# A change to a kernel

A Trainium2 kernel in raw Bass. Each change is traced through the code before it is run; then its result is given, and at the end why.

## The inputs

From the reference program:

~~~python
kernel_name = 'mk_perceiver_d1_seqx_r2_f82b91'
~~~

The reference program's inputs, by name, type and shape:

~~~text
x: float32 [16, 64, 512]
ctx_1024: float32 [16, 1601, 512]
mask_1x1xSxS2_if1: int32 [1, 1, 64, 1601]
L0_xattn_w_q: float32 [512, 512]
L0_xattn_b_q: float32 [512]
L0_xattn_w_k: float32 [512, 512]
L0_xattn_b_k: float32 [512]
L0_xattn_w_v: float32 [512, 512]
L0_xattn_b_v: float32 [512]
L0_xattn_w_o: float32 [512, 512]
L0_xattn_b_o: float32 [512]
L0_attn_wq: float32 [512, 512]
L0_attn_bq: float32 [512]
L0_attn_wk: float32 [512, 512]
L0_attn_bk: float32 [512]
L0_attn_wv: float32 [512, 512]
L0_attn_bv: float32 [512]
L0_attn_wo: float32 [512, 512]
L0_attn_bo: float32 [512]
L0_attn_rot_cos: float32 [2048, 16]
L0_attn_rot_sin: float32 [2048, 16]
L0_ffn_w_gate: float32 [2048, 512]
L0_ffn_w_up: float32 [2048, 512]
L0_ffn_w_down: float32 [512, 2048]
~~~

## The kernel

This version passes the check below. Parts that the changes do not touch are left out, as marked.

~~~python
from contextlib import ExitStack
import numpy as np
import concourse.bass as bass
import concourse.mybir as mybir
P = 128
B, S, D = 16, 64, 512
H, DK = 16, 32
S2 = 1601
FF = 2048
NC = D // DK
FFN_W = FF * D // 128
KC = D // P
ROWS = B * S
RT = ROWS // P
GROUPS = [range(0, RT // 2), range(RT // 2, RT)]
TILE_AT = [2 * (p % 4) + p // 4 for p in range(RT)]
G = D // P
PAIRS = H // 2
CH = -(-S2 // P)
S2P = S2 + S2 % 2
SB = 4
SW = -(-S2P // (2 * SB)) * 2
# ... lines 23 to 27 left out
TILE_OFF = [P * sum(TILE_CHUNKS[:j]) for j in range(TILES)]
TILE_COLS = [min(S2P, TILE_OFF[j] + P * TILE_CHUNKS[j]) - TILE_OFF[j] for j in range(TILES)]
# ... lines 30 to 50 left out
BANK = 512
# ... lines 52 to 55 left out
QSCALE = float(DK) ** -0.5
# ... lines 57 to 66 left out
class Ring:
    def __init__(self, banks, engines):
        self.banks, self.engines = banks, engines
    def bank(self, n):
# ... lines 71 to 73 left out
def build(nc, x, ctx, mask, xw_q, xb_q, xw_k, xb_k, xw_v, xb_v, xw_o, xb_o,
          aw_q, ab_q, aw_k, ab_k, aw_v, ab_v, aw_o, ab_o, rot_c, rot_s,
          w_gate, w_up, w_down, out):
    with ExitStack() as whole:
        def sem(name):
            return whole.enter_context(nc.semaphore(name))
        PS = whole.enter_context(nc.psum_tensor("PS", [P, 8, BANK], F32))
# ... lines 81 to 83 left out
        class Area:
            def __init__(self, start, end=size):
                self.at, self.end = start, end
            def put(self, name, shape, dt=F32):
                n = int(np.prod(shape[1:])) * (2 if dt == BF16 else 4)
                t = nc.alloc_sbuf_tensor_at(name, shape, dt, offset=base + self.at)
                self.at += -(-n // 32) * 32
                assert self.at <= self.end, (name, self.at, self.end)
                return t
# ... lines 93 to 95 left out
        featT = fixed.put("featT", [P, KC, ROWS])
# ... lines 97 to 124 left out
        pre = Area(turns_at, after_turns)
        x_n_at = pre.at
        x_n = pre.put("x_n", [P, RT, D])
        x_lo = Area(x_n_at).put("x_lo", [P, RT, KC, P], F32R)
        w_raw_at = [pre.at, pre.at + 4 * KC * D]
        w_raw = [pre.put(f"w_raw{i}", [P, KC, D]) for i in range(2)]
        wq_lo, wq_hi = (Area(at).put(n, [P, KC, D], F32R) for n, at in zip(("wq_lo", "wq_hi"), w_raw_at))
        rest = Area(after_turns)
        x_hi = rest.put("x_hi", [P, RT, KC, P], F32R)
        stat, mv = rest.put("stat", [P, RT, 6]), rest.put("mv", [P, RT, 2])
        rt_ = [rest.put(f"rt{i}", [P, RT]) for i in range(5)]
        two = Area(fixed.at, after_tiles)
        aw_at = two.at
        aw = {n: two.put("aw_" + n, [P, KC, D]) for n in ("xo", "v", "q", "k")}
        bias_at = two.at
        bias_rep = {n: two.put("bias_" + n, [P, D]) for n in ("xo", "v", "o")}
        bq_c, bk_c, bq_s = (two.put(n, [P, NC]) for n in ("bq_c", "bk_c", "bq_s"))
        rc, rs, qgain = (two.put(n, [P, 1]) for n in ("rc", "rs", "qgain"))
        rsq = two.put("rsq", [P, 2])
        st2, mv2 = two.put("st2", [P, RT, 6]), two.put("mv2", [P, RT, 2])
        r2 = [two.put(f"r2_{i}", [P, RT]) for i in range(5)]
        wpart = two.put("wpart", [P, 3, 4])
        wsum, wtot, wmean, wscale = (two.put(n, [P, 3]) for n in ("wsum", "wtot", "wmean", "wscale"))
        ident_b = two.put("ident_b", [P, P], BF16)
        late = Area(two.at)
        aw_out = Area(aw_at).put("aw_out", [P, KC, D])
        v2_at = late.at
        v2 = late.put("v2", [P, 2, B // 2, H // 2, DK + 1])
        vst_at = late.at
        vst = [late.put(f"vst{i}", [P, D]) for i in range(2)]
        h_sb_at = late.at
        h_sb = late.put("h_sb", [P, RT, D])
        q2_at = late.at
        q2 = late.put("q2", [P, ROWS // 4, NC])
        k2_at = late.at
        k2 = late.put("k2", [P, ROWS // 4, NC])
        raw_at = late.at
# ... lines 162 to 177 stand in the diff
            there = Area(v2_at + u * 4 * (B // 2) * (H // 2) * (DK + 1), vst_at)
            oT.append(there.put(f"oT{u}", [P, KC, ROWS // 2]))
            there = Area(k2_at + u * 2 * ROWS // 4 * NC, k2_at + (u + 1) * 2 * ROWS // 4 * NC)
            hqT.append(there.put(f"hqT{u}", [P, KC, ROWS // 2], BF16))
            hq += [there.put(f"hq{p}", [P, D], BF16) for p in GROUPS[u]]
        ffn = Area(raw_at, raw_at + 4 * FFN_W)
        gated = [ffn.put(f"gated{i}", [P, FF]) for i in range(2)]
        gq = [ffn.put(f"gq{i}", [P, FF], BF16) for i in range(2)]
        gqT = [ffn.put(f"gqT{i}", [P, FF // P, P], BF16) for i in range(2)]
# ... lines 187 to 219 left out
        OB = 3
# ... lines 221 to 248 left out
        def split_products(pe, psum, pairs, ready=None):
            n = len(pairs)
            for i, (lh, ll, rh, rl) in enumerate(pairs):
# ... lines 252 to 255 left out
                last = pe.matmul(psum, ll, rh, start=False, stop=(i == n - 1))
            return last
        def pe_fill(pe, b, s, n, first=False, part_ready=None):
# ... lines 259 to 265 left out
            bank = bank_of(s, n)
            if kind == "k":
                g = HG * (1 - s) + i
                gs = slice(g * P, (g + 1) * P)
                mm = split_products(pe, PS[:, bank, 0:TILE_COLS[j]], [
                    (wk_hi[:, k, gs], wk_lo[:, k, gs], c_hi[j][:, k, :], c_lo[j][:, k, :]) for k in range(KC)], part_ready)
            else:
                m = chunk_rows(i)
                cs = slice((i - TILE_C0[j]) * P, (i - TILE_C0[j]) * P + m)
                mm = split_products(pe, PS[0:m, bank, :], [
                    (c_hi[j][:, k, cs], c_lo[j][:, k, cs], wv_hi[:, k, :], wv_lo[:, k, :]) for k in range(KC)])
            mm.then_inc(filled, 1)
        def pe_phase(pe, b, s, fills, rows=None):
# ... lines 279 to 285 left out
            def scores(n):
# ... lines 287 to 296 left out
                for i in range(4):
                    for h in range(HG):
                        rows = slice(DK * i, DK * i + DK)
                        mm = pe.matmul(PS[S * h:S * h + S, i, 0:SW], q_now[rows, s, h, :],
                                       kT[rows, HG * s + h, n * SW:(n + 1) * SW], start=True, stop=True)
                mm.then_inc(qk_done, 1)
            def turn(i):
# ... lines 304 to 309 left out
                for part in range(2):
                    for c in PARTS[part]:
                        for h in range(HG):
                            rows = slice(S * h, S * h + S)
                            at = (c - PARTS[part][0]) * S
                            mm = pe.transpose(PS[:, 2 * part + h, at:at + S], prob[i][rows, c * P:(c + 1) * P],
# ... lines 316 to 318 left out
            def weigh(h):
# ... lines 320 to 328 left out
                for c in range(CH):
                    m = chunk_rows(c)
                    for i in range(4):
                        mm = pe.matmul(PS[DK * i:DK * i + DK, OB, S * h:S * h + S],
# ... lines 333 to 377 left out
        def empty_fill(eng_name, eng, b, s, n, first=False):
# ... lines 379 to 383 left out
            if kind == "k":
# ... lines 385 to 387 left out
                dst, src = kT[:, g, TILE_OFF[j]:TILE_OFF[j] + TILE_COLS[j]], src[:, 0:TILE_COLS[j]]
                if eng_name == "act":
                    ins = eng.activation(dst, src, ACT.Identity, bias=bk_col[:, g:g + 1])
# ... lines 391 to 398 left out
        def split(eng_name, eng, b, j, first=False):
# ... lines 400 to 563 left out
        def empty_pre(name, eng, f):
# ... lines 565 to 569 left out
            if f[0] == "x":
                t = f[1]
                eng.wait_ge(x_hi_ready, t + 1)
                ins = eng.tensor_tensor(x_lo[:, t, :, :], src.rearrange("p (k c) -> p k c", k=KC),
                                        x_hi[:, t, :, :].bitcast(F32), ALU.subtract)
            else:
                _, g, h = f
                dst = featT[:, g, h * BANK:(h + 1) * BANK]
                if name == "act":
                    eng.wait_ge(bias_ready, 1)
                    ins = eng.activation(dst, src, ACT.Identity, scale=-QSCALE, bias=bq_neg[:, g:g + 1])
                else:
                    ins = eng.tensor_scalar(dst, src, bq_col[:, g:g + 1], -QSCALE, ALU.add, ALU.mult)
# ... lines 583 to 591 left out
        def layernorm_scale(dve, tiles, stat, mv, r, step, sqrt_sem):
            before, group = tiles[0], tiles[0] // len(tiles)
# ... lines 594 to 597 left out
            for t in tiles:
                ins = dve.bn_aggr(mv[:, t, :], stat[:, t, :])
            ins.then_inc(step, 1)
            dve.wait_ge(step, n + 1)
            dve.tensor_scalar(r[0][:, ts], mv[:, ts, 1], EPS, None, ALU.add).then_inc(step, 1)
            dve.wait_ge(sqrt_sem, group + 1)
            dve.reciprocal(r[2][:, ts], r[1][:, ts]).then_inc(step, 1)
            dve.wait_ge(step, n + 3)
            dve.tensor_tensor(r[3][:, ts], r[0][:, ts], r[2][:, ts], ALU.mult).then_inc(step, 1)
            dve.wait_ge(step, n + 4)
            dve.tensor_tensor(r[2][:, ts], r[1][:, ts], r[3][:, ts], ALU.add).then_inc(step, 1)
            dve.wait_ge(step, n + 5)
            dve.tensor_scalar(r[3][:, ts], r[2][:, ts], 0.5, None, ALU.mult).then_inc(step, 1)
# ... lines 611 to 613 left out
        def layernorm_sqrt(act, tiles, r, step, sqrt_sem):
            before, group = tiles[0], tiles[0] // len(tiles)
            ts = slice(before, before + len(tiles))
            act.wait_ge(step, before + group * LN_STEPS + len(tiles) + 2)
            act.activation(r[1][:, ts], r[0][:, ts], ACT.Sqrt).then_inc(sqrt_sem, 1)
# ... lines 619 to 624 stand in the diff
        ln2_step, ln2_sqrt, h_ready = sem("ln2_step"), sem("ln2_sqrt"), sem("h_ready")
        ln3_step, ln3_sqrt, h3_ready = sem("ln3_step"), sem("ln3_sqrt"), sem("h3_ready")
        gain_step = sem("gain_step")
        v_stored = [sem(f"v_stored{i}") for i in range(2)]
        terns_of = (tern_gate, tern_up, tern_down)
# ... lines 630 to 634 left out
        raw_loaded = [sem(f"raw_loaded_{n}") for n in ("gate", "up", "down")]
        wpart_ready, wsum_ready, wtot_ready, wmean_step = (
            sem(n) for n in ("wpart_ready", "wsum_ready", "wtot_ready", "wmean_step"))
        w_scaled, w_taken, tern_ready = sem("w_scaled"), sem("w_taken"), sem("tern_ready")
        ident_b_ready = sem("ident_b_ready")
        quant_step, rounded, quantised = (sem(n) for n in ("quant_step", "rounded", "quantised"))
        gquant_step, grounded, gquantised = (sem(n) for n in ("gquant_step", "grounded", "gquantised"))
        stored = sem("stored")
        SMALL_LOADS = [(bias_rep["xo"], xb_o), (bias_rep["v"], ab_v), (bias_rep["o"], ab_o), (bq_c, ab_q),
                       (bk_c, ab_k), (rc, rot_c), (rs, rot_s)]
# ... lines 645 to 657 stand in the diff
        for t in range(RT + 1):
            parts = [[(w, (t, n), e) for w, e in (("gate", "act"), ("up", "dve"))] if t < RT else []
                     for n in range(FF // BANK)]
            TAIL += parts[0] + parts[1] + parts[2]
            if t >= 1:
                TAIL += [("g", (t - 1, n), "act") for n in range(2)]
            TAIL += parts[3]
            if t >= 1:
                TAIL.append(("down", t - 1, "dve"))
            if t == 3:
                TAIL += [("x", p, "act") for p in GROUPS[1]]
        TAIL_ENGINES = [f[2] for f in TAIL]
        TAIL_BANKS = [4 + n % 4 if n < SHARED else 6 + n % 2 if n < ALONE else (n - ALONE) % 8
                      for n in range(len(TAIL))]
        at2 = {f[:2]: n for n, f in enumerate(TAIL)}
        KV_READ = fill_count(B - 1, 0, NF[0] - 1)
        VALUES_READ = fill_count(B - 1, 0, max(n for n in range(NF[0]) if FILLS[0][n][0] == "v"))
        STEPS = 2 * PAIRS
        OCT = H // 2
        def emptied2_by(n):
            e = TAIL_ENGINES[n]
            return emptied2[e], sum(x == e for x in TAIL_ENGINES[:n + 1])
# ... lines 680 to 687 left out
        def fill2(pe, kind, i, half=None):
            n = at2[(kind, i)]
            bank = PS[:, TAIL_BANKS[n], :]
            if half != 1:
                same = [m for m in range(n) if TAIL_BANKS[m] == TAIL_BANKS[n]]
                if same:
                    pe.wait_ge(*emptied2_by(same[-1]))
                elif TAIL_BANKS[n] >= FB0:
                    pe.wait_ge(*emptied_at(B - 1, max(o for o in range(NF[0]) if FB0 + ALL_BANKS[o] == TAIL_BANKS[n])))
            part = range(KC) if half is None else range(2 * half, 2 * half + 2)
            def chunks4(lhs, rhs):
                for k in part:
                    mm = pe.matmul(bank, lhs(k), rhs(k), start=(k == 0), stop=(k == KC - 1))
                return mm
            if kind == "y":
                if i == 0:
                    pe.wait_ge(aw_loaded["xo"], 16)
                if i == RT - 1:
                    pe.wait_ge(o_taken, B * G + 1)
                mm = chunks4(lambda k: featT[:, k, rows_of(i)], lambda k: aw["xo"][:, k, :])
            elif kind == "h":
                pe.wait_ge(h_ready, i + 1)
                for k in range(KC):
                    mm = pe.transpose(bank[:, k * P:(k + 1) * P], h_sb[:, i, k * P:(k + 1) * P], ident[:, :])
# ... lines 712 to 731 stand in the diff
                    pe.wait_ge(o2_taken, STEPS // 2 * (i // 4 + 1))
                for k in range(KC):
                    mm = pe.transpose(bank[:, k * P:(k + 1) * P], o_sb[:, i, k * P:(k + 1) * P], ident[:, :])
            elif kind == "z":
                if i == 0:
                    pe.wait_ge(aw_loaded["o"], 16)
                if i in (GROUPS[0][0], GROUPS[1][0]) and half != 1:
                    pe.wait_ge(*emptied2_by(at2[("o", i + len(GROUPS[0]) - 1)]))
                mm = chunks4(lambda k: oT[i // 4][:, k, half_rows(i)], lambda k: aw_out[:, k, :])
            elif kind == "x":
# ... lines 742 to 744 left out
                for k in range(KC):
                    mm = pe.transpose(bank.bitcast(BF16)[:, k * P:(k + 1) * P], hq[i][:, k * P:(k + 1) * P],
                                      ident_b[:, :])
            elif kind in ("gate", "up"):
# ... lines 749 to 752 left out
                if t in (GROUPS[0][0], GROUPS[1][0]) and m == 0:
                    pe.wait_ge(*emptied2_by(at2[("x", t + len(GROUPS[0]) - 1)]))
                mm = chunks4(lambda k: hqT[t // 4][:, k, half_rows(t)],
                             lambda k: w[:, k * FF + m * BANK:k * FF + (m + 1) * BANK])
            elif kind == "g":
                t, m = i
                pe.wait_ge(gquantised, t + 1)
                for c in range(8):
                    mm = pe.transpose(bank.bitcast(BF16)[:, c * P:(c + 1) * P],
                                      gq[t % 2][:, (8 * m + c) * P:(8 * m + c + 1) * P], ident_b[:, :])
            else:
                if i == 0:
                    pe.wait_ge(tern_ready, 12)
                pe.wait_ge(*emptied2_by(at2[("g", (i, 1))]))
                for c in range(FF // P):
                    mm = pe.matmul(bank, gqT[i % 2][:, c, :], tern_down[:, c * D:(c + 1) * D],
                                   start=(c == 0), stop=(c == FF // P - 1))
            if half != 0:
                mm.then_inc(filled2, 1)
        def pe_tail(pe):
# ... lines 773 to 781 stand in the diff
                        for i in range(2):
                            at = ((2 * u + i) * H + OCT * octet + hh) * 4
                            mm = pe.matmul(PS[S * i:S * i + S, j - j0, hh * S:hh * S + S],
                                           q2[DK * j:DK * j + DK, at:at + 4, :].rearrange("p r c -> p (r c)"),
                                           k2[DK * j:DK * j + DK, at:at + 4, :].rearrange("p r c -> p (r c)"),
                                           start=True, stop=True)
                mm.then_inc(s2_done, 1)
            def self_turn(st):
# ... lines 790 to 793 left out
                for q in range(4):
                    mm = pe.transpose(PS[:, 2 + st % 2, q * P:(q + 1) * P], src[:, q * P:(q + 1) * P], ident[:, :])
                mm.then_inc(turned2, 1)
            def self_weigh(st):
                u, octet, j = place(st)
                pe.wait_ge(pT2_ready, st + 1)
                if st == 0:
                    pe.wait_ge(v2_ones, 1)
                    for n in range(SHARED - 4, SHARED):
                        if TAIL_BANKS[n] in (4, 5):
                            pe.wait_ge(*emptied2_by(n))
                else:
                    pe.wait_ge(o2_taken, st)
                if st in (0, STEPS // 2):
                    pe.wait_ge(v2_loaded[u], 16 * RT)
                for q in range(4):
                    for par in range(2):
                        for i in range(2):
                            keys = slice(S * par, S * par + S)
                            mm = pe.matmul(PS[S * i:S * i + S, 4 + par, q * (DK + 1):(q + 1) * (DK + 1)],
                                           pT2[st % 2][keys, q, S * i:S * i + S],
                                           v2[keys, u, 2 * j + i, 4 * octet + q, :], start=True, stop=True)
                mm.then_inc(pv2_done, 1)
            def attend(u, fills):
                first, last = STEPS // 2 * u, STEPS // 2 * (u + 1) - 1
                self_scores(first // 2)
                fill2(pe, *fills[0], 0)
                for st in range(first, last + 1):
                    if st % 2 and st < last:
                        self_scores(st // 2 + 1)
# ... lines 824 to 847 stand in the diff
                fill2(pe, kind, i)
        def act_empty(act, kind, i):
            n = at2[(kind, i)]
            src = PS[:, TAIL_BANKS[n], :]
            act.wait_ge(filled2, n + 1)
# ... lines 853 to 864 stand in the diff
                    act.wait_ge(pv2_done, STEPS // 2)
                ins = act.activation(oT[i // 4][:, :, half_rows(i)], src.rearrange("p (k c) -> p k c", k=KC), ACT.Copy)
            elif kind == "x":
                ins = act.activation(hqT[i // 4][:, :, half_rows(i)],
                                     src.bitcast(BF16)[:, 0:D].rearrange("p (k c) -> p k c", k=KC), ACT.Copy)
            elif kind == "gate":
                t, m = i
                if t >= 2:
                    act.wait_ge(gquantised, t - 1)
                ins = act.activation(gated[t % 2][:, m * BANK:(m + 1) * BANK], src, ACT.Silu,
                                     scale=dq_gate[:, t:t + 1])
            else:
                t, m = i
                ins = act.activation(gqT[t % 2][:, 8 * m:8 * m + 8, :].rearrange("p c r -> p (c r)"),
                                     src.bitcast(BF16), ACT.Copy)
            ins.then_inc(emptied2["act"], 1)
# ... lines 881 to 889 stand in the diff
                first, last = STEPS // 2 * u, STEPS // 2 * (u + 1) - 1
                for st in range(first, last + 2):
                    if st <= last:
                        act.wait_ge(shifted2, st + 1)
                        act.activation(p2[st % 2][:, :, :], p2[st % 2][:, :, :], ACT.Exp).then_inc(exp2_done, 1)
                    if st > first:
                        t = st - 1
                        act.wait_ge(turned2, t + 1)
                        if t >= 2:
# ... lines 899 to 907 stand in the diff
            layernorm_sqrt(act, GROUPS[1], r2, ln2_step, ln2_sqrt)
            for q in range(4):
# ... lines 910 to 927 stand in the diff
                act_empty(act, "o", p)
            layernorm_sqrt(act, GROUPS[0], r2, ln3_step, ln3_sqrt)
            for p in GROUPS[0]:
                act_empty(act, "x", p)
            layernorm_sqrt(act, GROUPS[1], r2, ln3_step, ln3_sqrt)
            for n in range(at2[("gate", (0, 0))], len(TAIL)):
                if TAIL_ENGINES[n] == "act":
                    act_empty(act, *TAIL[n][:2])
        def pool_tail(pool):
            pool.wait_ge(aw_loaded["small"], SMALLS * 16)
            for t in range(RT):
                pool.wait_ge(x_again[t // 4], 16)
                pool.tensor_tensor(x_res[:, t, :], x_res[:, t, :], bias_rep["xo"][:, :], ALU.add).then_inc(xo_added, 1)
# ... lines 941 to 956 stand in the diff
        def dve_empty(dve, kind, i):
            n = at2[(kind, i)]
            src = PS[:, TAIL_BANKS[n], :]
            if kind == "y":
                dve.wait_ge(xo_added, i + 1)
            if kind == "v" and i >= 2:
                dve.wait_ge(v_stored[i % 2], 16 * (i // 2))
            if kind == "z":
                dve.wait_ge(o_added, i + 1)
            dve.wait_ge(filled2, n + 1)
# ... lines 967 to 976 stand in the diff
        def dve_tail(dve):
            def total_weights(i):
# ... lines 979 to 988 stand in the diff
                dve.wait_ge(w_scaled, 4 * i + q + 1)
                dve.tensor_scalar(terns_of[i][:, part], raw[:, part], -MAGIC, 1.0, ALU.add, ALU.min).then_inc(w_taken, 1)
                dve.wait_ge(w_taken, 4 * i + q + 1)
                dve.tensor_scalar(terns_of[i][:, part], terns_of[i][:, part], -1.0, None,
                                  ALU.max).then_inc(tern_ready, 1)
            def added_rows(first):
                return lambda p: dve.wait_ge(*emptied2_by(at2[(first, p)]))
            def normalise2(tiles):
                layernorm_scale(dve, tiles, st2, mv2, r2, ln2_step, ln2_sqrt)
                for p in tiles:
                    dve.tensor_scalar(h_sb[:, p, :], x_res[:, p, :], mv2[:, p, 0:1], r2[4][:, p:p + 1],
                                      ALU.subtract, ALU.mult).then_inc(h_ready, 1)
            normalise2(GROUPS[0])
            dve_empty(dve, "y", RT - 2)
            dve_empty(dve, "y", RT - 1)
            layernorm_moments(dve, GROUPS[1], added_rows("y"), x_res, st2, ln2_step)
            normalise2(GROUPS[1])
            dve.tensor_tensor(rsq[:, 0:1], rc[:, :], rc[:, :], ALU.mult).then_inc(gain_step, 1)
            dve.tensor_tensor(rsq[:, 1:2], rs[:, :], rs[:, :], ALU.mult).then_inc(gain_step, 1)
            dve.wait_ge(gain_step, 2)
# ... lines 1009 to 1025 stand in the diff
                sums = PS[:, 4:6, 0:4 * (DK + 1)].rearrange("p a (q d) -> p a q d", d=DK + 1)
                rl = rl2[:, st % 2, :].rearrange("p (a q) -> p a q", a=2)
                dve.reciprocal(rl, sums[:, :, :, DK]).then_inc(rl2_ready, 1)
                dve.wait_ge(rl2_ready, st + 1)
                o = o_sb[:, 4 * u + j, OCT * DK * octet:OCT * DK * (octet + 1)].rearrange(
                    "p (q a d) -> p a q d", a=2, d=DK)
                dve.tensor_tensor(o, sums[:, :, :, 0:DK], rl.unsqueeze(3).to_broadcast([P, 2, 4, DK]),
                                  ALU.mult).then_inc(o2_taken, 1)
            def attend(u):
                first, last = STEPS // 2 * u, STEPS // 2 * (u + 1) - 1
                for st in range(first, last + 1):
                    bank = PS[:, st % 2, :].rearrange("p (a k) -> p a k", k=S)
                    dve.wait_ge(s2_done, st // 2 + 1)
                    dve.tensor_reduce(m2[:, st % 2, :], bank, AX.X, ALU.max).then_inc(max2_ready, 1)
                    dve.wait_ge(max2_ready, st + 1)
                    if st >= 2:
                        dve.wait_ge(turned2, st - 1)
                    dve.tensor_tensor(p2[st % 2][:, :, :], bank, m2[:, st % 2, :].unsqueeze(2).to_broadcast([P, 8, S]),
# ... lines 1044 to 1065 stand in the diff
                dve.wait_ge(h3_ready, before + len(tiles))
                dve.tensor_reduce(am[:, ts], h3[:, ts, :], AX.X, ALU.max,
                                  apply_absolute_value=True).then_inc(quant_step, 1)
                dve.wait_ge(quant_step, base + 1)
# ... lines 1070 to 1072 left out
                dve.tensor_scalar(dq[:, ts], am[:, ts], 1.0 / 127.0, None, ALU.mult).then_inc(quant_step, 1)
                dve.wait_ge(quant_step, base + 4)
                dve.tensor_scalar(qs[:, ts], qs[:, ts], 127.0, None, ALU.mult).then_inc(quant_step, 1)
                dve.tensor_scalar(dq_gate[:, ts], dq[:, ts], wmean[:, 0:1], None, ALU.mult).then_inc(quant_step, 1)
                dve.tensor_scalar(dq_up[:, ts], dq[:, ts], wmean[:, 1:2], None, ALU.mult).then_inc(quant_step, 1)
                dve.wait_ge(quant_step, base + 7)
            def normalise3(tiles):
                for p in tiles:
                    dve.tensor_scalar(h3[:, p, :], x_res[:, p, :], mv2[:, p, 0:1], r2[4][:, p:p + 1],
                                      ALU.subtract, ALU.mult).then_inc(h3_ready, 1)
            def quantise(tiles):
                for p in tiles:
                    row = h3[:, p, :]
                    dve.tensor_scalar(row, row, qs[:, p:p + 1], MAGIC, ALU.mult, ALU.add).then_inc(rounded, 1)
                    dve.wait_ge(rounded, p + 1)
                    dve.tensor_scalar(hq[p][:, :], row, -MAGIC, 127.0, ALU.add, ALU.min).then_inc(quantised, 1)
            layernorm_moments(dve, GROUPS[0], added_rows("z"), x_res, st2, ln3_step)
            layernorm_scale(dve, GROUPS[0], st2, mv2, r2, ln3_step, ln3_sqrt)
            normalise3(GROUPS[0])
            row_scales(GROUPS[0])
# ... lines 1093 to 1100 stand in the diff
                kind, t, e = TAIL[n]
                if e != "dve":
                    continue
                src = PS[:, TAIL_BANKS[n], :]
                if kind == "down":
                    dve.wait_ge(filled2, n + 1)
                    dve.scalar_tensor_tensor(out=x_res[:, t, :], in0=src, scalar=dq2[:, t:t + 1],
                                             in1=x_res[:, t, :], op0=ALU.mult, op1=ALU.add).then_inc(emptied2["dve"], 1)
# ... lines 1109 to 1111 left out
                dve.wait_ge(*emptied2_by(at2[("gate", (t, i))]))
                dve.wait_ge(filled2, n + 1)
                dve.scalar_tensor_tensor(out=g, in0=src, scalar=dq_up[:, t:t + 1], in1=g, op0=ALU.mult,
                                         op1=ALU.mult).then_inc(emptied2["dve"], 1)
                if i == FF // BANK - 1:
                    row = gated[t % 2][:, :]
                    dve.wait_ge(*emptied2_by(n))
# ... lines 1119 to 1125 left out
                    dve.tensor_scalar(dq2[:, t:t + 1], am2[:, t:t + 1], wmean[:, 2:3], 1.0 / 127.0, ALU.mult,
                                      ALU.mult).then_inc(gquant_step, 1)
# ... lines 1128 to 1141 left out
        def sync_tail(sp):
            sp.wait_ge(filled, VALUES_READ)
            for name, src in (("xo", xw_o), ("v", aw_v)):
                sp.dma_start(aw[name][:, :, :], src).then_inc(aw_loaded[name], 16)
            sp.wait_ge(filled, KV_READ)
            for dst, src in SMALL_LOADS:
                sp.dma_start(dst[:, :], src).then_inc(aw_loaded["small"], 16)
            x_rows = x.rearrange("(j u p) d -> u p j d", u=2, p=P)
            for u in range(2):
                sp.dma_start(x_res[:, 4 * u:4 * u + 4, :], x_rows[u]).then_inc(x_again[u], 16)
            for name, src in (("q", aw_q), ("k", aw_k)):
                sp.dma_start(aw[name][:, :, :], src).then_inc(aw_loaded[name], 16)
            sp.wait_ge(o_taken, B * G + 1)
            sp.dma_start(raw[:, :], w_gate).then_inc(raw_loaded[0], 16)
            sp.wait_ge(filled2, at2[("y", RT - 1)] + 1)
            sp.dma_start(aw_out[:, :, :], aw_o).then_inc(aw_loaded["o"], 16)
            v_rows = v_scratch.rearrange("(t p) d -> t p d", p=P)
            v_keys = v_scratch.rearrange("r d -> (r d)").rearrange("(j u iq par t d) -> u par t j iq d",
                                                                   j=4, u=2, par=2, t=S, d=DK)
            def load_values(p):
                u, j = p // 4, p % 4
                sp.wait_ge(v_stored[p % 2], 16 * (p // 2 + 1))
                for par in range(2):
                    sp.dma_start(v2[S * par:S * par + S, u, 2 * j:2 * j + 2, :, 0:DK].rearrange("p i q d -> p (i q) d"),
                                 v_keys[u, par, :, j]).then_inc(v2_loaded[u], 16)
            for p in range(RT):
                sp.wait_ge(*emptied2_by(at2[("v", p)]))
                sp.dma_start(v_rows[TILE_AT[p]], vst[p % 2][:, :]).then_inc(v_stored[p % 2], 16)
                if p:
                    load_values(p - 1)
            load_values(RT - 1)
            for i in (1, 2):
                sp.wait_ge(w_taken, 4 * i)
                sp.dma_start(raw[:, :], RAW_WEIGHTS[i]).then_inc(raw_loaded[i], 16)
            out_rows = out.rearrange("(t p) d -> t p d", p=P)
            for t in range(RT):
                sp.wait_ge(*emptied2_by(at2[("down", t)]))
                sp.dma_start(out_rows[TILE_AT[t]], x_res[:, t, :]).then_inc(stored, 16)
            sp.wait_ge(stored, 16 * RT)
        block = whole.enter_context(nc.Block())
        @block.sync
        def _(sp):
            sp.dma_start(w_raw[0][:, 0:2, :], xw_k[:, 0:2, :]).then_inc(w_first, 16)
            cols = slice(TILE_OFF[2], TILE_OFF[2] + TILE_COLS[2])
            sp.dma_start(c_raw[2][:, 0:2, :], ctx[0, :, 0:2, cols]).then_inc(c_first, 16)
            sp.dma_start(w_raw[0][:, 2:4, :], xw_k[:, 2:4, :]).then_inc(w_loaded[0], 16)
            sp.dma_start(c_raw[2][:, 2:4, :], ctx[0, :, 2:4, cols]).then_inc(c_loaded[2], 16)
            for dst, src in ((bk_col, xb_k), (bv_col, xb_v), (bq_col, xb_q)):
                sp.dma_start(dst[:, :], src).then_inc(small_loaded, 16)
            load_tile(sp, 0, 0)
            load_tile(sp, 0, 1)
            sp.dma_start(w_raw[1][:, :, :], xw_v).then_inc(w_loaded[1], 16)
            load_tile(sp, 0, 3)
            sp.dma_start(x_n[:, :, :], x.rearrange("(t p) d -> p t d", p=P)).then_inc(x_loaded, 16)
            sp.wait_ge(w_lo_ready, 2)
            sp.wait_ge(w_hi_ready, 2)
            sp.dma_start(w_raw[0][:, :, :], xw_q).then_inc(w_loaded[0], 16)
            for half in range(2):
                sp.dma_start(nmask[64 * half:64 * half + 64, 0:S2].bitcast(I32), mask).then_inc(mask_loaded, 16)
            for b in range(B - 1):
                for j in TILE_ORDER:
                    sp.wait_ge(filled, fill_count(b, 0, TILE_LAST[j]))
# ... lines 1204 to 1206 left out
        def _(pool):
# ... lines 1208 to 1215 left out
            for i in range(4):
                ins = pool.memset(prob[i][:, S2W:CH * P], 0.0)
# ... lines 1218 to 1220 left out
        def _(act):
# ... lines 1222 to 1266 left out
        def _(dve):
# ... lines 1268 to 1334 left out
        def _(pe):
# ... lines 1336 to 1343 left out
            def turn_rows():
                for t in range(RT):
                    bank = pre_bank(pre_at[("x", t, 0)])
                    pe.wait_ge(x_normed, t + 1)
                    for k in range(KC):
                        mm = pe.transpose(PS[:, bank, k * P:(k + 1) * P], x_n[:, t, k * P:(k + 1) * P], ident[:, :])
                    mm.then_inc(pre_filled, 1)
            def queries(g):
                for h in range(2):
                    bank = pre_bank(pre_at[("q", g, h)])
# ... lines 1354 to 1360 left out
                    mm = split_products(pe, PS[:, bank, :].rearrange("p (t c) -> p t c", c=P), [
# ... lines 1362 to 1426 left out
~~~

## The check

Each version is built for the chip and then run in the instruction-level simulator with its race detector on. The run must end, and the outputs must be finite and agree with the reference within bounds. A version can fail by a data race, a semaphore race, a deadlock, NaN or inf, wrong values, a read of memory that it has not written, or a refusal by the build. The simulator fills memory that was never written with NaN and refuses most reads of bytes that still belong to an earlier tile. The race detector takes semaphore waits and drains, with what follows from them, as order. Queue order serves between TensorE's matmuls and transposes, except in the row-tile case below; on another engine it does not order a compute instruction's write after an earlier compute instruction's read, whatever the distance. It also counts as data races, when nothing orders them, two engines on one PSUM bank and 32-partition quadrant, reads included; two matmuls from different row tiles of one tiling mode into one bank and quadrant; and two Pool instructions in which different Q7 cores both read or both write the same 16 partitions, the cores being counted from each operand's start partition. A wait on an engine's compute instruction covers its earlier compute instructions. Most reads of SBUF or PSUM bytes last written under another tensor's name are refused, padding included.

## Change 1, to the kernel above

~~~diff
--- before.py
+++ after.py
@@ -162,16 +162,17 @@
         raw = late.put("raw", [P, FFN_W])
         tern_gate = late.put("tern_gate", [P, FFN_W], BF16)
         o_sb = late.put("o_sb", [P, RT, D])
+        m2, rl2 = (late.put(n, [P, 2, 8]) for n in ("m2", "rl2"))
+        ones = late.put("ones", [P, P])
         p2 = [Area(bias_at + i * 4 * D).put(f"p2_{i}", [P, 8, S]) for i in range(2)]
         over_v = Area(aw_at + 4 * KC * D, aw_at + 4 * KC * D * 2)
-        pT2 = [over_v.put(f"pT2_{i}", [P, 4, P]) for i in range(2)]
-        m2, rl2 = (over_v.put(n, [P, 2, 8]) for n in ("m2", "rl2"))
+        last_quarter = Area(aw_at + 4 * KC * D * 4 - 2 * FF, aw_at + 4 * KC * D * 4)
+        pT2 = [last_quarter.put(f"pT2_{i}", [P, 4, P]) for i in range(2)]
         am, qs, dq, dq_gate, dq_up, am2, qs2, dq2 = (
             over_v.put(n, [P, RT]) for n in ("am", "qs", "dq", "dq_gate", "dq_up", "am2", "qs2", "dq2"))
         terns = Area(aw_at + 4 * KC * D * 2, aw_at + 4 * KC * D * 4)
         tern_up = Area(h_sb_at, q2_at).put("tern_up", [P, FFN_W], BF16)
         tern_down = terns.put("tern_down", [P, FFN_W], BF16)
-        abs_down = Area(vst_at, h_sb_at).put("abs_down", [P, FF], BF16)
         h3 = Area(q2_at, k2_at).put("h3", [P, RT, D])
         oT, hqT, hq = [], [], []
         for u in range(2):
@@ -619,6 +620,7 @@
         aw_loaded = {n: sem("aw_loaded_" + n) for n in ("xo", "v", "q", "k", "o", "small")}
         xo_added = sem("xo_added")
         x_again = [sem(f"x_again{u}") for u in range(2)]
+        ones_there = sem("ones_there")
         o_added = sem("o_added")
         filled2 = sem("filled2")
         emptied2 = {"act": sem("emptied2_act"), "dve": sem("emptied2_dve")}
@@ -645,13 +647,15 @@
         SMALLS = len(SMALL_LOADS)
         v_scratch = nc.dram_tensor("v_scratch", [ROWS, D], F32).ap()
         RAW_WEIGHTS = (w_gate, w_up, w_down)
-        TAIL = [("y", p, "dve") for p in range(RT)]
-        for group in GROUPS:
-            TAIL += [("h", p, "act") for p in group] + [("v", p, "dve") for p in group]
-        TAIL += [("q", (0, n), "act") for n in range(4)] + [("k", (0, n), "dve") for n in range(4)]
+        TAIL = [("y", p, "dve") for p in range(RT)] + [("h", p, "act") for p in GROUPS[0]]
+        TAIL += [("v", p, "dve") for p in GROUPS[0]] + [("h", p, "act") for p in GROUPS[1]]
+        TAIL += [("q", n, "act") for n in range(NC // 2)]
+        TAIL += [("k", n, "dve") for n in range(NC // 2)]
+        TAIL.insert(len(TAIL) - NC // 2 - 6, ("w", 0, "dve"))
+        TAIL.insert(len(TAIL) - 2, ("w", 1, "dve"))
         SHARED = len(TAIL)
-        TAIL += [("q", (1, n), "act") for n in range(4)] + [("k", (1, n), "dve") for n in range(4)]
-        TAIL += [("o", p, "act") for p in GROUPS[0]] + [("z", p, "dve") for p in GROUPS[0]]
+        TAIL += [("v", p, "dve") for p in GROUPS[1]]
+        TAIL += [("o", p, "act") for p in GROUPS[0]] + [("w", 2, "dve")] + [("z", p, "dve") for p in GROUPS[0]]
         ALONE = len(TAIL)
         TAIL += [("o", p, "act") for p in GROUPS[1]] + [("z", p, "dve") for p in GROUPS[1]]
         TAIL += [("x", p, "act") for p in GROUPS[0]]
@@ -712,20 +716,23 @@
             elif kind == "v":
                 if i == 0:
                     pe.wait_ge(aw_loaded["v"], 16)
-                if i in (GROUPS[0][0], GROUPS[1][0]):
+                if i in (GROUPS[0][0], GROUPS[1][0]) and half != 1:
                     pe.wait_ge(*emptied2_by(at2[("h", i + len(GROUPS[0]) - 1)]))
                 mm = chunks4(lambda k: featT[:, k, rows_of(i)], lambda k: aw["v"][:, k, :])
+            elif kind == "w":
+                pe.wait_ge(wsum_ready, i + 1)
+                pe.wait_ge(ones_there, 1)
+                mm = pe.matmul(bank[:, 0:1], ones[:, :], wsum[:, i:i + 1], start=True, stop=True)
             elif kind in ("q", "k"):
-                u, m = i
-                if i == (0, 0):
+                if i == 0:
                     pe.wait_ge(aw_loaded[kind], 16)
-                for cc in (range(4) if half is None else part):
-                    c = 4 * m + cc
+                for cc in range(2):
+                    c = 2 * i + cc
                     for k in range(KC):
                         for j in range(4):
-                            mm = pe.matmul(bank[32 * j:32 * j + 32, cc * P:(cc + 1) * P],
+                            mm = pe.matmul(bank[32 * j:32 * j + 32, cc * 256:cc * 256 + 256],
                                            aw[kind][:, k, DK * c:DK * c + DK],
-                                           featT[:, k, (2 * j + u) * P:(2 * j + u + 1) * P],
+                                           featT[:, k, j * 256:(j + 1) * 256],
                                            start=(k == 0), stop=(k == KC - 1))
             elif kind == "o":
                 if i in (GROUPS[0][0], GROUPS[1][0]):
@@ -773,9 +780,9 @@
             def self_scores(m):
                 if m:
                     pe.wait_ge(shifted2, 2 * m)
-                if m in (0, STEPS // 4):
-                    pe.wait_ge(*emptied2_by(at2[("k", (4 * m // STEPS, 3))]))
-                    pe.wait_ge(*emptied2_by(at2[("q", (4 * m // STEPS, 3))]))
+                else:
+                    pe.wait_ge(*emptied2_by(at2[("k", NC // 2 - 1)]))
+                    pe.wait_ge(*emptied2_by(at2[("q", NC // 2 - 1)]))
                 u, octet, j0 = place(2 * m)
                 for hh in range(OCT):
                     for j in (j0, j0 + 1):
@@ -824,24 +831,18 @@
                     self_turn(st)
                     if st > first:
                         self_weigh(st - 1)
-                    if st < last:
-                        h = st - first + 1
+                    if st != last - 1:
+                        h = min(st - first + 1, 7)
                         fill2(pe, *fills[h // 2], h % 2)
-            fill2(pe, "y", RT - 1)
-            for group in GROUPS:
-                for kind in ("h", "v"):
-                    for p in group:
-                        fill2(pe, kind, p)
-            for kind in ("q", "k"):
-                for m in range(4):
-                    fill2(pe, kind, (0, m))
-            attend(0, [("q", (1, m)) for m in range(4)])
-            fill2(pe, "k", (1, 0))
+            for kind, i, _ in TAIL[RT - 1:SHARED]:
+                fill2(pe, kind, i)
+            attend(0, [("v", p) for p in GROUPS[1]])
             self_weigh(STEPS // 2 - 1)
-            for m in range(1, 4):
-                fill2(pe, "k", (1, m))
-            for p in GROUPS[0]:
-                fill2(pe, "o", p)
+            fill2(pe, "o", 0)
+            fill2(pe, "o", 1)
+            fill2(pe, "o", 2)
+            fill2(pe, "o", 3)
+            fill2(pe, "w", 2)
             attend(1, [("z", p) for p in GROUPS[0]])
             self_weigh(STEPS - 1)
             for kind, i, _ in TAIL[ALONE:]:
@@ -853,12 +854,11 @@
             if kind == "h":
                 ins = act.activation(featT[:, :, rows_of(i)], src.rearrange("p (k c) -> p k c", k=KC), ACT.Copy)
             elif kind == "q":
-                u, m = i
-                if i == (0, 0):
+                if i == 0:
                     act.wait_ge(gain_step, 4)
-                for cc in range(4):
-                    c = 4 * m + cc
-                    ins = act.activation(q2[:, u * P:(u + 1) * P, c], src[:, cc * P:(cc + 1) * P], ACT.Identity,
+                for cc in range(2):
+                    c = 2 * i + cc
+                    ins = act.activation(q2[:, :, c], src[:, cc * 256:cc * 256 + 256], ACT.Identity,
                                          scale=qgain[:, 0:1], bias=bq_s[:, c:c + 1])
             elif kind == "o":
                 if i == 0:
@@ -881,9 +881,9 @@
         def act_tail(act):
             def sum_weights(i, q):
                 act.wait_ge(raw_loaded[i], 16)
-                dst = abs_down[:, :] if i == 2 else terns_of[i][:, q * FF:(q + 1) * FF]
-                if i == 2:
-                    act.wait_ge(wpart_ready, 4 * i + q)
+                dst = terns_of[i][:, q % 3 * FF:(q % 3 + 1) * FF]
+                if q == 3:
+                    act.wait_ge(wpart_ready, 4 * i + 1)
                 act.activation(dst, raw[:, q * FF:(q + 1) * FF], ACT.Abs,
                                accum_out=wpart[:, i, q:q + 1]).then_inc(wpart_ready, 1)
             def attend(u):
@@ -899,9 +899,6 @@
                             act.wait_ge(pv2_done, t - 1)
                         act.activation(pT2[t % 2][:, :, :].rearrange("p q c -> p (q c)"), PS[:, 2 + t % 2, :],
                                        ACT.Copy).then_inc(pT2_ready, 1)
-                    if u == 0 and (st - first) % 2:
-                        m = (st - first) // 2
-                        act_empty(act, "q", (1, m))
             layernorm_sqrt(act, GROUPS[0], r2, ln2_step, ln2_sqrt)
             for p in GROUPS[0]:
                 act_empty(act, "h", p)
@@ -910,18 +907,14 @@
                 sum_weights(0, q)
             for p in GROUPS[1]:
                 act_empty(act, "h", p)
-            for m in range(4):
-                act_empty(act, "q", (0, m))
+            for m in range(NC // 2):
+                act_empty(act, "q", m)
             for q in range(4):
                 sum_weights(1, q)
             attend(0)
-            act.wait_ge(v_stored[0], 16 * RT // 2)
-            act.wait_ge(v_stored[1], 16 * RT // 2)
-            for q in range(2):
-                sum_weights(2, q)
             for p in GROUPS[0]:
                 act_empty(act, "o", p)
-            for q in range(2, 4):
+            for q in range(4):
                 sum_weights(2, q)
             attend(1)
             for p in GROUPS[1]:
@@ -941,16 +934,14 @@
             pool.wait_ge(o_taken, B * G + 1)
             pool.memset(v2[:, :, :, :, DK:DK + 1], 1.0).then_inc(v2_ones, 1)
             pool.tensor_copy(ident_b[:, :], ident[:, :]).then_inc(ident_b_ready, 1)
+            pool.memset(ones[:, :], 1.0).then_inc(ones_there, 1)
             for i in range(3):
                 if i == 1:
                     for t in range(RT):
                         pool.wait_ge(h_ready, t + 1)
                         pool.tensor_tensor(x_res[:, t, :], x_res[:, t, :], bias_rep["o"][:, :],
                                            ALU.add).then_inc(o_added, 1)
-                pool.wait_ge(wsum_ready, i + 1)
-                pool.partition_all_reduce(wtot[:, i:i + 1], wsum[:, i:i + 1], P,
-                                          bass.bass_isa.ReduceOp.add).then_inc(wtot_ready, 1)
-                pool.wait_ge(wmean_step, 2 * i + 2)
+                pool.wait_ge(wmean_step, i + 1)
                 for q in range(4):
                     part = raw[:, q * FF:(q + 1) * FF]
                     pool.tensor_scalar(part, part, wscale[:, i:i + 1], MAGIC, ALU.mult, ALU.add).then_inc(w_scaled, 1)
@@ -967,10 +958,11 @@
             if kind == "v":
                 ins = dve.tensor_tensor(vst[i % 2][:, :], src, bias_rep["v"][:, :], ALU.add)
             elif kind == "k":
-                u, m = i
-                ins = dve.tensor_tensor(k2[:, u * P:(u + 1) * P, 4 * m:4 * m + 4].rearrange("p r c -> p c r"),
-                                        src.rearrange("p (c r) -> p c r", c=4),
-                                        bk_c[:, 4 * m:4 * m + 4].unsqueeze(2).to_broadcast([P, 4, P]), ALU.add)
+                for cc in range(2):
+                    c = 2 * i + cc
+                    ins = dve.tensor_scalar(k2[:, :, c], src[:, cc * 256:cc * 256 + 256], bk_c[:, c:c + 1], None, ALU.add)
+            elif kind == "w":
+                ins = dve.tensor_scalar(wmean[:, i:i + 1], src[:, 0:1], 1.0 / (FF * D), 1e-5, ALU.mult, ALU.max)
             else:
                 ins = dve.tensor_tensor(x_res[:, i, :], src, x_res[:, i, :], ALU.add)
             ins.then_inc(emptied2["dve"], 1)
@@ -979,10 +971,8 @@
                 dve.wait_ge(wpart_ready, 4 * i + 4)
                 dve.tensor_reduce(wsum[:, i:i + 1], wpart[:, i, :], AX.X, ALU.add).then_inc(wsum_ready, 1)
             def mean_weight(i):
-                dve.wait_ge(wtot_ready, i + 1)
-                dve.tensor_scalar(wmean[:, i:i + 1], wtot[:, i:i + 1], 1.0 / (FF * D), 1e-5, ALU.mult,
-                                  ALU.max).then_inc(wmean_step, 1)
-                dve.wait_ge(wmean_step, 2 * i + 1)
+                dve_empty(dve, "w", i)
+                dve.wait_ge(*emptied2_by(at2[("w", i)]))
                 dve.reciprocal(wscale[:, i:i + 1], wmean[:, i:i + 1]).then_inc(wmean_step, 1)
             def ternary(i, q):
                 part = slice(q * FF, (q + 1) * FF)
@@ -1009,17 +999,19 @@
             dve.tensor_scalar(qgain[:, :], rsq[:, 0:1], rsq[:, 1:2], QSCALE, ALU.add, ALU.mult).then_inc(gain_step, 1)
             dve.wait_ge(gain_step, 3)
             dve.tensor_scalar(bq_s[:, :], bq_c[:, :], qgain[:, 0:1], None, ALU.mult).then_inc(gain_step, 1)
-            for p in range(4):
+            for p in GROUPS[0]:
                 dve_empty(dve, "v", p)
             total_weights(0)
             mean_weight(0)
-            for p in range(4, RT):
-                dve_empty(dve, "v", p)
-                ternary(0, p - 4)
-            for m in range(4):
-                dve_empty(dve, "k", (0, m))
-            total_weights(1)
+            for q in range(4):
+                ternary(0, q)
+            for m in range(6):
+                if m == 5:
+                    total_weights(1)
+                dve_empty(dve, "k", m)
             mean_weight(1)
+            for m in range(6, NC // 2):
+                dve_empty(dve, "k", m)
             def take_output2(st):
                 u, octet, j = place(st)
                 dve.wait_ge(pv2_done, st + 1)
@@ -1044,22 +1036,24 @@
                                       ALU.subtract).then_inc(shifted2, 1)
                     if st - first >= 2:
                         take_output2(st - 2)
-                    if u == 0 and st % 2 and st >= 1:
-                        ternary(1, st // 2)
-                    if u == 1 and (st - first) in (3, 5, 7):
-                        dve_empty(dve, "z", (st - first) // 2 - 1)
+                    if st - first in (3, 5, 7):
+                        m = (st - first) // 2 - 1
+                        dve_empty(dve, "z" if u else "v", m if u else 4 + m)
+                        if u:
+                            ternary(2, m)
+                    if u == 0 and st in (2, 3, 4, 5):
+                        ternary(1, st - 2)
             attend(0)
             take_output2(STEPS // 2 - 2)
-            dve_empty(dve, "k", (1, 0))
+            dve_empty(dve, "v", RT - 1)
             take_output2(STEPS // 2 - 1)
-            for m in range(1, 4):
-                dve_empty(dve, "k", (1, m))
             total_weights(2)
             mean_weight(2)
             attend(1)
             take_output2(STEPS - 2)
             dve_empty(dve, "z", 3)
             take_output2(STEPS - 1)
+            ternary(2, 3)
             def row_scales(tiles):
                 before, group = tiles[0], tiles[0] // len(tiles)
                 ts, base = slice(before, before + len(tiles)), 7 * group
@@ -1093,8 +1087,6 @@
             quantise(GROUPS[0])
             for p in GROUPS[1]:
                 dve_empty(dve, "z", p)
-            for q in range(4):
-                ternary(2, q)
             layernorm_moments(dve, GROUPS[1], added_rows("z"), x_res, st2, ln3_step)
             layernorm_scale(dve, GROUPS[1], st2, mv2, r2, ln3_step, ln3_sqrt)
             for n in range(at2[("gate", (0, 0))], len(TAIL)):
~~~

### Trace

1. The diff, hunk by hunk.
   - Layout: `m2`, `rl2` and a new `ones` go after `o_sb`. `pT2` moves from the `aw["v"]` bytes to the end of the `aw["k"]` bytes. `abs_down` goes.
   - Semaphores: `ones_there` is added.
   - `TAIL`: v tiles 4..7 move past `SHARED`, q and k become 8 fills each, and w0, w1, w2 are inserted.
   - `fill2`: new kind "w" (a matmul by `ones`), and q/k outputs 256 columns wide.
   - `self_scores`: waits for the k and q evacuation only at m = 0.
   - PE order: `attend(0)` is given v4..v7 as fills.
   - ACT: q evacuation, |w| scratch and `sum_weights` order change.
   - Pool: `ones` memset is added, the all-reduce is removed, and it waits on `wmean_step` i+1.
   - DVE: k and w evacuation, `mean_weight`, and the order of v, k and ternary work.

2. `TAIL` indices. y takes 0..7, h0..3 8..11, v0..3 12..15, h4..7 16..19. Then come 8 q and 8 k, length 36. The first insert is at 36-8-6 = 22, after q1. Length is then 37 and the second insert is at 35: k0 is at 29, so k5 is at 34, w1 at 35, k6 and k7 at 36 and 37. `SHARED` is 38, so v4..v7 are 38..41. DVE empties v0..3, w0, k0..5, w1, k6, k7, which is the `TAIL` order, so the counts of `emptied2_by` hold.

3. Does w0 or w1 block a fill that its own input needs? w0 waits `wsum_ready` 1, from `total_weights(0)`, after ACT's four `sum_weights(0, q)`, which follow only h0..h3. No cycle there. w1 waits `wsum_ready` 2, from DVE before k5 is emptied, after ACT's `sum_weights(1, q)`, which follow q7. Those need `raw_loaded[1]`, hence `w_taken` 4 from `ternary(0, q)`, which DVE issues before k0. Pool's `wmean_step` i+1 matches the single increment left in `mean_weight`. PE reaches k4 (33) and w1 (35) with bank 4+35%4 = 7, whose last holder is 31 (k2), emptied before `total_weights(1)`. This closes.

4. |w| scratch. Quarter 3 lands on columns 0..2047, where quarter 0 wrote, and `act.wait_ge(wpart_ready, 4 * i + 1)` puts it behind that write. For i = 2 the columns stop at 3*FF, so `tern_down`'s last quarter, where `pT2` now sits (4096 bytes = 2*2048), stays untouched. `ternary(2, 3)` comes after `take_output2(STEPS - 1)`, so `pT2` has been read by then.

5. `pT2` over `aw["k"]`. The first `pT2` write follows `turned2`, from PE after all k matmuls on the same queue (MATMULs complete in program order, as the Trainium skill's TensorE page says). Closed.

6. `ones`: Pool writes it after `o_taken`, and PE waits `ones_there` before the matmul. Growth is 128 + 512 bytes; `size` is in omitted lines, so the space total cannot be formed.

7. q and k geometry. Row group j of 256 columns, `j * 256`, equals the old pairs (2j, 2j+1) of 128. `cc * 256` for cc in 0, 1 fills 512 fp32, one bank. DVE writes `k2[:, :, c]` with c = 2i+cc up to 15. Legal and consistent.

8. v tiles inside `attend(0)`. The PE loop with first = 0, last = 7: fills[0] half 0 before st 0, half 1 at st 0, so v4 (bank 6+38%2 = 6) is filled at once; its predecessor in bank 6 is 34 (k5), already emptied. DVE empties it where `st - first in (3, 5, 7)`: m = 0 at st 3, `dve_empty(dve, "v", 4)`. So v4 leaves PSUM only in DVE's st = 3 trip.

9. What must DVE pass before that? In its st = 2 trip it runs `take_output2(0)`, beginning `dve.wait_ge(pv2_done, st + 1)`, so `pv2_done` >= 1. That increment is from PE's `self_weigh(0)`, called in PE's st = 1 trip. It first does `pe.wait_ge(v2_loaded[u], 16 * RT)`: u = 0, value 128.

10. Who brings `v2_loaded[0]` to 128? `load_values(p)` has u = p // 4, and increments twice by 16 per p. For p = 0..3 that is 4*32 = 128, so all four calls are needed, `load_values(3)` included. No other line increments it.

11. When does SP issue `load_values(3)`? The unchanged loop is `sp.wait_ge(*emptied2_by(at2[("v", p)]))`, then the store, then `if p: load_values(p - 1)`. Trips p = 0..3 issue `load_values` 0, 1 and 2, leaving the count at 96. Trip p = 4 first waits for the evacuation of v4, stores it, and only then calls `load_values(3)`.

12. Is there a way round? SP waits for DVE's count through index 38, which is v4 itself; no later DVE evacuation can supply it, as DVE is in order and stopped. DVE waits at st = 2 for `pv2_done` 1. PE waits in `self_weigh(0)` for 128 with 96 on the semaphore. The cycle is SP → DVE → PE → SP. Before the change, all eight v tiles were emptied before DVE's `attend(0)`, so trip p = 4 was never held up. The first-pass fill halves do not help: v4 is filled, but only DVE empties it.

13. A further place. `p2` sits at `bias_at + i * 4 * D`; `bias_rep` is laid out xo, v, o at 2048 bytes each, so `p2[1]` covers `bias_rep["v"]`. DVE writes `p2[1]` at st = 1, and v4's evacuation at st = 3 would read `bias_rep["v"]` over those bytes, while ACT's `Exp` also works on them. That would be a stale-tile read and a race, but DVE never gets to st = 3.

14. Is the st = 1 write of `p2[1]` itself a race with the reads of `bias_rep["v"]` by v0..3? `mean_weight(0)` waits on DVE's `emptied2` at w0, later than v3, which covers those reads. No earlier failure here.

15. Weighing. The printed lines show no earlier fault. The stop in steps 8 to 12 rests on fixed counts (96 against 128) and holds on every schedule; the overlaid bias in step 13 lies behind it. The forecast is a hang, with SP, PE and DVE waiting on one another.

Verdict before the run: it deadlocks (chance of passing: 2 in 100).

### Result

The version failed with a data race.

~~~text
RaceCondition: Single-core race (core 0)
READ(featT_50) without proper synchronization with prior op WRITE(featT_50) which is Activation instruction #847, but this READ is only synchronized with Activation instructions through #846.
Prior Instruction I-2472 : ACT Activation wait:S[filled2]>=18 out=[dt.float32@featT_50_set+384:[[4096, 128], [1024, 4], [1, 128]]] in=[dt.float32@PS_set+2560:[[4096, 128], [1, 512]], 0, 1, 0] func=ActivationFunctionType.Copy  update:S[emptied2_act]++1
Current Instruction I-21287 :  PE Matmult out=[dt.float32@PS_set+133120:[[4096, 32], [1, 256]]] in=[dt.float32@featT_50_set+256:[[4096, 128], [1, 256]], dt.float32@aw_q_107_set:[[2048, 128], [1, 32]]] start_tensor_calc=True stop_tensor_calc=False tile_size=(128, 32) tile_position=(0, 32) 
~~~

## Trying a fix

The message names a q0 matmul in bank 4: column tile j=1 reads `featT` columns 256..511. The unsynchronised write is h5's evacuation (`filled2` >= 18, bank 5, columns from 384), ACT #847. Bank 4's reuse wait covers only h4, #846. `TAIL` now puts v4, whose branch waits for h7, after q, so q needs that wait.
The repair must also remove hidden faults. SP issues `load_values(3)` and raw load 1 only after v4, or v4..v7, are emptied in `attend(0)`. PE needs `v2_loaded[0]` 128 before DVE empties v4; `total_weights(1)` needs raw load 1 before k5. SP must work group by group.
`p2[1]` overwrites `bias_rep["v"]` before v4 reads it; `bias_rep["o"]` bytes are free after `o_added` RT, without added space.

~~~diff
--- before.py
+++ after.py
@@ -165,5 +165,5 @@
         m2, rl2 = (late.put(n, [P, 2, 8]) for n in ("m2", "rl2"))
         ones = late.put("ones", [P, P])
-        p2 = [Area(bias_at + i * 4 * D).put(f"p2_{i}", [P, 8, S]) for i in range(2)]
+        p2 = [Area(bias_at + i * 8 * D).put(f"p2_{i}", [P, 8, S]) for i in range(2)]
         over_v = Area(aw_at + 4 * KC * D, aw_at + 4 * KC * D * 2)
         last_quarter = Area(aw_at + 4 * KC * D * 4 - 2 * FF, aw_at + 4 * KC * D * 4)
@@ -727,4 +727,5 @@
                 if i == 0:
                     pe.wait_ge(aw_loaded[kind], 16)
+                    pe.wait_ge(*emptied2_by(at2[("h", RT - 1)]))
                 for cc in range(2):
                     c = 2 * i + cc
@@ -1044,4 +1045,5 @@
                     if u == 0 and st in (2, 3, 4, 5):
                         ternary(1, st - 2)
+            dve.wait_ge(o_added, RT)
             attend(0)
             take_output2(STEPS // 2 - 2)
@@ -1157,11 +1159,11 @@
                     sp.dma_start(v2[S * par:S * par + S, u, 2 * j:2 * j + 2, :, 0:DK].rearrange("p i q d -> p (i q) d"),
                                  v_keys[u, par, :, j]).then_inc(v2_loaded[u], 16)
-            for p in range(RT):
-                sp.wait_ge(*emptied2_by(at2[("v", p)]))
-                sp.dma_start(v_rows[TILE_AT[p]], vst[p % 2][:, :]).then_inc(v_stored[p % 2], 16)
-                if p:
-                    load_values(p - 1)
-            load_values(RT - 1)
-            for i in (1, 2):
+            for i, group in enumerate(GROUPS, 1):
+                for p in group:
+                    sp.wait_ge(*emptied2_by(at2[("v", p)]))
+                    sp.dma_start(v_rows[TILE_AT[p]], vst[p % 2][:, :]).then_inc(v_stored[p % 2], 16)
+                    if p > group[0]:
+                        load_values(p - 1)
+                load_values(group[-1])
                 sp.wait_ge(w_taken, 4 * i)
                 sp.dma_start(raw[:, :], RAW_WEIGHTS[i]).then_inc(raw_loaded[i], 16)
~~~

The h7 wait covers every ACT write of `featT` before q0, and ACT reaches h7 without q or w0. SP now supplies 4 * 32 = 128 on `v2_loaded[0]` and raw load 1 from v0..v3 and `ternary(0, q)` alone; raw load 2 follows v7 and `ternary(1, q)`. Pool's `o_added` needs only `h_ready` and the first weight's scaling, so DVE's new wait closes no cycle. No tensor grows. The risk is a further hidden race involving left-out lines or the moved buffers. Chance of passing: 80 in 100.

The patched version passed the check.

The pass confirms the patch as a whole: its waits and order hold in the simulator, no chip ran it, and no hunk was tested alone. It cures the fault. It gives up an overlap: DVE waits for all eight `o_added` before st = 0, though `p2[1]` is first written at st = 1; the repeated wait at k0 adds nothing. "needs only `h_ready` and the first weight's scaling" leaves out Pool's earlier waits for `aw_loaded["small"]`, `x_again` and `o_taken`. The eight `h_ready` already imply them, through `xo_added` and the `o_taken` wait of the last y fill, so the new wait still closes no cycle. The try also puts the evacuation of v4..v7 in `attend(0)`; v7 is emptied just after that call.

## Why change 1 failed

The Trainium skill's architecture page gives the rule: engines run in parallel and synchronise only through semaphores. Before the change, v4 stood ahead of q0 in PE's order and its `at2[("h", i + len(GROUPS[0]) - 1)]` wait protected q0's reads too. The two stops rest on a second rule: an in-order queue cannot supply what its own blocked entry waits for. A chip could read stale `featT` too; that is a real read-after-write hazard, not run.

The trace in hindsight. Step 7 examined the q/k geometry and called it "Legal and consistent" without asking who had finished writing the `featT` columns. No step listed the waits carried by the moved v4. Step 2 had placed h4..7 at 16..19, and q0 follows at 20; `same` for that entry ends at 16, which shows h5..h7 unwaited.

Step 3 is also false. It closed w1 on `w_taken` 4, but SP loads `raw` for i = 1 only after its loop over all eight v stores, and v4 is emptied in `attend(0)`, after `total_weights(1)`. DVE would thus stop before k5, and PE at w1, so the cycle of steps 8 to 12 is a later one, never reached. Neither stop was run, as both lie behind the race. Step 15's "The printed lines show no earlier fault" is therefore false twice over.

The patched version has neither stop: `load_values(group[-1])` and the first `raw` load come before the v4 store, and the second `raw` load follows v7. Step 13's overlay on the "v" bias is gone as well: the stride `i * 8 * D` puts `p2[1]` over the "o" bias, behind the `o_added` wait.

To carry over. When a change moves a fill to a later place in an engine's order, list the semaphore waits that travelled with it, and for every reader now left ahead of them check that its own waits, or earlier ones in its engine's order, reach the last write to each of the columns it reads.
